# A change to a kernel

A Trainium2 kernel in raw Bass. Each change is traced through the code before it is run; then its result is given, and at the end why.

## The inputs

From the reference program:

~~~python
kernel_name = 'mk_gnn_resnorm_d4_gnn_r64_f63da3'
~~~

The reference program's inputs, by name, type and shape:

~~~text
x: float32 [50000, 128]
src: int32 [25000]
dst: int32 [25000]
edge_attr_64: float32 [25000, 64]
edge_weight: float32 [25000]
L0_gnn_W0: float32 [128, 128]
L0_gnn_b0: float32 [128]
L0_gnn_We: float32 [3, 64, 128]
L0_gnn_be: float32 [3, 128]
L0_gnn_Wg: float32 [3, 128, 512]
L0_gnn_att_src: float32 [3, 4, 128]
L0_gnn_att_dst: float32 [3, 4, 128]
L0_gnn_bg: float32 [3, 128]
L0_gnn_gamma: float32 [3, 128]
L0_gnn_beta: float32 [3, 128]
L1_gnn_W1: float32 [128, 128]
L1_gnn_b1: float32 [128]
L1_gnn_W2: float32 [128, 128]
L1_gnn_b2: float32 [128]
L2_gnn_W: float32 [128, 128]
L2_gnn_b: float32 [128]
L3_gnn_W1: float32 [256, 128]
L3_gnn_b1: float32 [128]
L3_gnn_W2: float32 [256, 128]
L3_gnn_b2: float32 [128]
~~~

## The kernel

This version passes the check below. Parts that the changes do not touch are left out, as marked.

~~~python
from contextlib import ExitStack
import concourse.bass as bass
from concourse import mybir
F32 = mybir.dt.float32
I32 = mybir.dt.int32
ALU = mybir.AluOpType
ACT = mybir.ActivationFunctionType
AX = mybir.AxisListType
P = 128
D = 128
DE = 64
HEADS = 4
# ... lines 13 to 17 left out
ROW = 256
QUAD = P // GB
STEP = QUAD // HEADS
KEY, COEF, SELF, ALPHA = 2, 3, 6, 8
def sizes(n_nodes, n_edges):
    nb = max(-(-n_edges // (P * GB)), -(-(n_nodes + 1) // (2 * P * GB)))
# ... lines 24 to 37 left out
def skewed(eng, total, lag, step, span=2):
    lo = (lag + 1 + span) // 2 * 2
    hi = lo + max(total - lo, 0) // span * span
    def fixed(n):
        step(lambda behind: Batch(0, n - behind, span) if 0 <= n - behind < total else None)
    for n in range(min(lo, total + lag)):
        fixed(n)
    if hi > lo:
        with eng.Fori(0, (hi - lo) // span, 1) as i:
            for u in range(span):
                step(lambda behind: Batch(i, lo + u - behind, span))
    for n in range(hi, total + lag):
        fixed(n)
# ... lines 51 to 53 left out
class Chain:
    def __init__(self, eng, sem, per_turn=0):
        self.eng, self.sem, self.n, self.per_turn, self.turn = eng, sem, 0, per_turn, None
    def begin(self, turn):
        assert self.turn is None or self.n == self.per_turn, (self.n, self.per_turn)
        self.turn, self.n = turn, 0
    def step(self, ins):
        self.n += 1
        ins.then_inc(self.sem, 1)
        self.eng.wait_ge(self.sem, self.turn.count(self.per_turn, self.n) if self.turn else self.n)
# ... lines 64 to 87 left out
    def __init__(self, slots, nodes, rows=None):
        self.slots, self.nodes, self.rows = slots, nodes, rows
def program(nc, io, n_nodes, n_edges):
    nb, n_slots, n_rows_nodes = sizes(n_nodes, n_edges)
    n_tiles = nb * GB
# ... lines 93 to 95 left out
    with ctx:
        def sb(name, shape, dt=F32):
            return ctx.enter_context(nc.sbuf_tensor(name, shape, dt))
# ... lines 99 to 117 left out
        meta = sb("meta", [P, n_tiles, 12])
# ... lines 119 to 149 left out
        node_map = sb("node_map", [P, 2, n_tiles, 4])
        src_map, dst_map = node_map[:, 0, :, :], node_map[:, 1, :, :]
# ... lines 152 to 235 left out
        def edge_structure():
            with ExitStack() as c, Semaphores(nc) as sem:
                def s(name, shape, dt=F32):
                    return c.enter_context(nc.sbuf_tensor(name, shape, dt))
# ... lines 240 to 259 left out
                with nc.Block() as block:
# ... lines 261 to 325 left out
                    def _(dve):
# ... lines 327 to 393 left out
                        st(nc.vector.tensor_copy(parts(meta[:, :, 1]), bank[6][:, 2 * rq:4 * rq].rearrange("p (j q) -> p j q", j=2)))
                        st(nc.vector.memset(val[:, 1, :], 1.0))
                        st(nc.vector.tensor_tensor(val[:, 2, :], tst[:, :], row_no[:, :], ALU.mult))
                        st(nc.vector.tensor_scalar(tail_bound[:, :], tst[:, :], 0.5, 2.0 * FAR, ALU.subtract, ALU.mult))
# ... lines 398 to 402 left out
                        for k in range(2):
                            st(nc.vector.tensor_scalar(parts(dst_map[:, :, 1 + k]),
                                                       bank[2][:, 2 * k * rq:(2 * k + 2) * rq].rearrange("p (j q) -> p j q", j=2),
                                                       1.0, None, ALU.add))
                        st(nc.vector.memset(dst_map[:, :, 3], 1.0))
# ... lines 408 to 412 left out
        def layer_weights(w_first, b_first, beta_col, bias):
            with ExitStack() as c, Semaphores(nc) as sem:
                def s(name, shape, dt=F32):
                    return c.enter_context(nc.sbuf_tensor(name, shape, dt))
# ... lines 417 to 425 left out
                with nc.Block() as block:
# ... lines 427 to 457 left out
                    def _(dve):
                        st = Chain(dve, chain).step
# ... lines 460 to 476 left out
                        st(nc.vector.tensor_tensor(flat_w, flat_w, head_av[:, :].unsqueeze(2).to_broadcast([P, 3 * HEADS, D]),
                                                   ALU.subtract))
# ... lines 479 to 487 left out
                        for l in range(3):
                            st(nc.vector.scalar_tensor_tensor(bias[:, l, 0, :], bias[:, l, 0, :], bias_av[:, l:l + 1], fold[:, l, :],
                                                              ALU.subtract, ALU.subtract))
# ... lines 491 to 495 left out
        def node_chain(w_first, b_first, beta_col, bias):
            n_batches = 2 * nb
            with ExitStack() as c, Semaphores(nc) as sem:
                def s(name, shape, dt=F32):
                    return c.enter_context(nc.sbuf_tensor(name, shape, dt))
# ... lines 501 to 521 left out
                placed, fetched = (ctx.enter_context(nc.semaphore(f"map_{what}")) for what in ("placed", "fetched"))
                b_x, b_rows, b_y, b_t = bank[0], bank[1], bank[2:5], [None, bank[5], bank[6]]
                def node_rows(l, b):
                    return batch_rows(tables[l].nodes, b.batch())
                def flat(t):
                    return t[:, :, :].rearrange("p g d -> p (g d)")
                with nc.Block() as block:
                    @block.sync
                    def _(sp):
# ... lines 531 to 566 left out
                        skewed(sp, n_batches, 12, step, 4)
# ... lines 568 to 573 left out
                    def _(pool):
                        skip = nc.gpsimd.to_reg(n_rows_nodes - 1)
                        def place(t):
                            nc.gpsimd.indirect_dma_start(
                                out=row_map, out_offset=bass.IndirectOffsetOnAxis(ap=slot_node[:, t:t + 1], axis=0),
                                in_=dst_map[:, t, :], in_offset=None, bounds_check=skip, oob_is_err=False).then_inc(placed, 16)
                        def fetch(t):
                            nc.gpsimd.indirect_dma_start(
                                out=src_map[:, t, :], out_offset=None, in_=row_map,
# ... lines 583 to 589 left out
                        def map_step(t):
                            for u in (t, t + 1):
                                if u < n_tiles:
                                    place(u)
                                else:
                                    fetch(u - n_tiles)
                        for n in range(n_batches + 7):
                            if 7 <= n:
                                add_rows(1, n - 7)
                            if n < n_batches:
                                hold(pool, first_made, n - 2)
                                if n == nb:
                                    pool.wait_ge(placed, 16 * n_tiles)
# ... lines 603 to 607 left out
                        pool.wait_ge(fetched, 16 * n_tiles)
                    @block.tensor
                    def _(pe):
# ... lines 611 to 658 left out
                        skewed(pe, n_batches, 7, step, 4)
                    @block.scalar
                    def _(act):
# ... lines 662 to 720 left out
                        skewed(act, n_batches, 10, step, 4)
                    @block.vector
                    def _(dve):
                        def beta_k(l):
                            return beta_w[:, l:l + 1, :].to_broadcast([P, GB, D])
                        def invert(l, b):
                            r = b.half
                            dve.wait_ge(dev_made[l], b.count(1, 1))
                            nc.vector.reciprocal(dev[l][r][:, :], dev[l][r][:, :]).then_inc(inverse[l], 1)
# ... lines 730 to 780 left out
                        def last_invert(b):
                            r = b.half
                            dve.wait_ge(z_dev, b.count(1, 1))
                            nc.vector.reciprocal(dev[3][r][:, :], dev[3][r][:, :]).then_inc(z_inverse, 1)
# ... lines 785 to 835 left out
                        skewed(dve, n_batches, 10, step, 4)
        def first_slots(w_first, b_first, beta_col):
            with ExitStack() as c, Semaphores(nc) as sem:
                def pairs(name, shape=(P, GB * P)):
                    return [c.enter_context(nc.sbuf_tensor(f"{name}{r}", list(shape), F32)) for r in range(2)]
                def fours(name):
                    return [c.enter_context(nc.sbuf_tensor(f"{name}{r}", [P, GB * P], F32)) for r in range(4)]
                xt, hidden = pairs("slot_xt"), pairs("slot_hidden")
                ht, rows, pick, pick_t = (fours(n) for n in ("slot_ht", "slot_rows", "slot_pick", "slot_pick_t"))
                x = [c.enter_context(nc.sbuf_tensor(f"slot_x{r}", [P, GB, D], F32)) for r in range(4)]
                gathered = [ctx.enter_context(nc.semaphore(f"gathered_raw{r}")) for r in range(4)]
                now_key = pairs("now_key", (P, GB))
                scores = [c.enter_context(nc.sbuf_tensor(f"slot_scores{r}", [P, P], F32)) for r in range(4)]
                ea = [c.enter_context(nc.sbuf_tensor(f"slot_ea{r}", [DE, GB * P], F32)) for r in range(4)]
# ... lines 850 to 859 left out
                with nc.Block() as block:
                    @block.sync
                    def _(sp):
                        sp.dma_start(tail_list, dst_row[P - 1:P, :]).then_inc(tails_in, 16)
                        sp.wait_ge(tails_in, 16)
                        for k in range(n_tails):
                            n = min(P, n_tiles - k * P)
# ... lines 867 to 900 left out
                        skewed(sp, nb, 4, step, 4)
# ... lines 902 to 918 left out
                    def _(pe):
# ... lines 920 to 966 left out
                        skewed(pe, nb, 2, step, 64)
                    @block.scalar
                    def _(act):
# ... lines 970 to 994 left out
                        skewed(act, nb, 2, step, 4)
                    @block.vector
                    def _(dve):
                        def step(at):
                            b = at(0)
                            if b:
                                r = b.half
                                t = bass.ds(b.batch() * GB, GB)
                                nc.vector.tensor_copy(now_key[r][:, :], meta[:, t, KEY]).then_inc(key_read, 1)
# ... lines 1004 to 1020 left out
                        skewed(dve, nb, 2, step, 4)
        def edge_scores(l, first, second, t_in, t_mid, t_out, start, end, solo=False):
            n_part, patch = end - start, l and not start
            with ExitStack() as c, Semaphores(nc) as sem:
                def s(name, shape, dt=F32):
                    return c.enter_context(nc.sbuf_tensor(f"{name}_s{l + 3 * solo}", shape, dt))
# ... lines 1027 to 1042 left out
                gathered = [ctx.enter_context(nc.semaphore(f"gathered{l + 3 * solo}_{r}")) for r in range(4)]
                tails_in = ctx.enter_context(nc.semaphore(f"tails_in{l + 3 * solo}"))
# ... lines 1045 to 1067 left out
                with nc.Block() as block:
                    @block.sync
                    def _(sp):
# ... lines 1071 to 1075 left out
                        def load_rows(b, h):
# ... lines 1077 to 1079 left out
                            sp.dma_start(flat(x[h][b.slot]), batch_rows(t_in.nodes, 2 * start + b.twin(h).batch())).then_inc(x_in[h][b.slot], 16)
# ... lines 1081 to 1088 left out
                        def store_middle(b, h):
# ... lines 1090 to 1092 left out
                            sp.dma_start(batch_rows(t_mid.nodes, 2 * start + b.twin(h).batch()), flat(mid[h][b.slot])).then_inc(mid_stored[h][b.slot], 16)
                        def store_rows(b, h):
# ... lines 1095 to 1097 left out
                            sp.dma_start(batch_rows(t_out.nodes, 2 * start + b.twin(h).batch()), flat(z[h][b.slot])).then_inc(z_stored[h][b.slot], 16)
# ... lines 1099 to 1162 left out
                        skewed(sp, n_part, 6 if solo else 5, step_solo if solo else step_two if first else step_one, 4)
# ... lines 1164 to 1171 left out
                    def _(pool):
# ... lines 1173 to 1195 left out
                        if l == 0:
                            nc.gpsimd.tensor_copy(src_row[:, :], src_map[:, :, 0]).then_inc(rows_known, 1)
                            pool.wait_ge(rows_known, 1)
                        if patch:
                            for k in range(n_tails):
                                n = min(P, n_tiles - k * P)
# ... lines 1202 to 1215 left out
                    def _(pe):
# ... lines 1217 to 1342 left out
                        skewed(pe, n_part, 3 if solo else 1 if first else 3, step_solo if solo else step_two if first else step_one, 4)
                    @block.scalar
                    def _(act):
# ... lines 1346 to 1454 left out
                        skewed(act, n_part, 3 if solo else 2, step_solo if solo else step_two if first else step_one, 4)
                    @block.vector
                    def _(dve):
# ... lines 1458 to 1462 left out
                        def difference(b):
# ... lines 1464 to 1467 left out
                            nc.vector.tensor_tensor(flat(delta[r]), flat(src_got[b.slot]), b_spread[:, :],
                                                    ALU.subtract).then_inc(delta_made, 1)
                        def middle(b, h):
# ... lines 1471 to 1491 left out
                        def scale(b, h):
                            n = nth(b, h)
                            dve.wait_ge(z_dev, n.count(1, 1))
                            nc.vector.reciprocal(dev[side(b, h)][:, :], dev[side(b, h)][:, :]).then_inc(z_inverse, 1)
# ... lines 1496 to 1498 left out
                        def step_two(at):
# ... lines 1500 to 1509 left out
                            if b:
                                residual(b, 1)
                                scale(b, 0)
                                middle(b, 1)
                                moments(b, 1)
                            b = at(0)
                            if b:
# ... lines 1517 to 1519 left out
                                middle(b, 0)
# ... lines 1521 to 1541 left out
                        def step_solo(at):
# ... lines 1543 to 1546 left out
                            if b:
                                residual(b, 0)
                                middle(b, 0)
# ... lines 1550 to 1554 left out
                        skewed(dve, n_part, 3 if solo else 2, step_solo if solo else step_two if first else step_one, 4)
        def softmax(layer):
            with ExitStack() as c, Semaphores(nc) as sem:
                lr, sr = (c.enter_context(nc.sbuf_tensor(f"{n}_{layer}", [rq, HEADS, ROW], F32)) for n in ("edge_r", "self_r"))
                inverse = c.enter_context(nc.sbuf_tensor(f"inverse_{layer}", [P, 2, 4 * rq], F32))
                shift = c.enter_context(nc.sbuf_tensor(f"self_shift_{layer}", [P, HEADS], F32))
                ends_made, turned, chain, edge_in, self_in, edge_ready, shift_made, self_spread, self_ready, less_max, edge_exp, self_exp = (
# ... lines 1562 to 1574 stand in the diff
                with nc.Block() as block:
                    @block.sync
                    def _(sp):
# ... lines 1578 to 1582 left out
                    def _(pool):
                        if layer == 0:
                            pool.wait_ge(ew_out, 1)
                        pool.wait_ge(edge_in, 32)
# ... lines 1587 to 1605 stand in the diff
                                st(nc.gpsimd.tensor_tensor(meta[:, :, SELF + k], dst_map[:, :, 1 + k], dst_map[:, :, 1 + k], ALU.mult))
                            st(nc.gpsimd.tensor_tensor(coef[0], coef[0], w_part[:, :], ALU.mult))
                    @block.scalar
                    def _(act):
                        if layer == 0:
                            act.wait_ge(ew_turned, 1)
                            for k in range(3):
                                ins = nc.scalar.copy(ew_rows[:, k, :], bank[4 + k][0:rq, 0:ROW])
                            ins.then_inc(ew_out, 1)
# ... lines 1615 to 1617 left out
                            ins = nc.scalar.activation(sr[:, h, :], seg_f[:, h, :], ACT.Identity, bias=shift[0:rq, h:h + 1])
                        ins.then_inc(self_ready, 1)
                        act.wait_ge(less_max, 1)
# ... lines 1621 to 1626 stand in the diff
                            pe.wait_ge(ew_ready, 2)
                            nc.tensor.matmul(bank[7][:, 0:3], ones[:, :], ew_sum[:, 0:3], start=True, stop=True)
                            for k in range(3):
# ... lines 1630 to 1632 left out
                            ins.then_inc(ew_turned, 1)
# ... lines 1634 to 1649 left out
                    def _(dve):
                        ch = Chain(dve, chain)
                        st = ch.step
                        if layer == 0:
                            nc.vector.tensor_reduce(ew_sum[:, 0:3], ew[:, :, :], AX.X, ALU.add).then_inc(ew_ready, 1)
                            dve.wait_ge(ew_ready, 1)
                            for k in range(3):
                                ins = nc.vector.tensor_scalar(ew[:, k, :], ew[:, k, :], be1[:, k:k + 1], None, ALU.add)
                            ins.then_inc(ew_ready, 1)
# ... lines 1659 to 1664 stand in the diff
                        dve.wait_ge(self_in, 32)
                        st(nc.vector.tensor_tensor(sr[:, :, :], sr[:, :, :], tail_bound[:, :].unsqueeze(1).to_broadcast([rq, HEADS, ROW]),
                                                   ALU.min))
# ... lines 1668 to 1670 left out
                        for h in range(HEADS):
                            c_h = att_shift[0:rq, layer, h:h + 1]
                            ins = nc.vector.scalar_tensor_tensor(lr[:, h, :], seg_f[:, h, :], c_h, lr[:, h, :], ALU.subtract, ALU.add)
# ... lines 1674 to 1679 left out
                        nc.vector.tensor_tensor(lr[:, :, :], lr[:, :, :], seg_f[:, :, :], ALU.subtract).then_inc(less_max, 1)
                        nc.vector.tensor_tensor(sr[:, :, :], sr[:, :, :], seg_f[:, :, :], ALU.subtract).then_inc(less_max, 1)
# ... lines 1682 to 1687 left out
                        for k in range(2):
                            dve.wait_ge(sum_turned, k + 1)
                            st(nc.vector.reciprocal(inverse[:, k, :], bank[4 + k][:, 0:4 * rq]))
                            for h in (2 * k, 2 * k + 1):
                                o = (h % 2) * 2 * rq
                                st(nc.vector.tensor_tensor(meta[:, :, ALPHA + h].rearrange("p (q j) -> p j q", j=2),
                                                           bank[2 + k][:, o:o + 2 * rq].rearrange("p (j q) -> p j q", j=2),
                                                           inverse[:, k, o:o + 2 * rq].rearrange("p (j q) -> p j q", j=2), ALU.mult))
        def carry(dve, b, sems, tails, flags, carried, sums, dve_pace):
# ... lines 1697 to 1704 left out
            nc.vector.tensor_tensor(carried[r][:, :, :], flags[:, :, 0:2], t[:, 0:GB].unsqueeze(2).to_broadcast([P, GB, 2]),
# ... lines 1706 to 1708 left out
        def attend(l):
            last = l == 2
            with ExitStack() as c, Semaphores(nc) as sem:
                def s(name, shape, dt=F32):
                    return c.enter_context(nc.sbuf_tensor(f"{name}_m{l}", shape, dt))
# ... lines 1714 to 1718 left out
                part, half_sum, agg = (pairs(n) for n in ("part", "half_sum", "agg"))
# ... lines 1720 to 1743 left out
                with nc.Block() as block:
                    @block.sync
                    def _(sp):
# ... lines 1747 to 1812 left out
                        skewed(sp, nb, 6 if last else 7, step_last if last else step, 4)
# ... lines 1814 to 1822 left out
                    def _(pool):
                        def step(at):
                            b = at(0)
                            if b:
                                r = b.half
                                pool.wait_ge(m_made, b.count(4, 4))
                                nc.gpsimd.tensor_tensor(flat(part[r]), flat(part[r]), flat(half_sum[r]), ALU.add).then_inc(parts_added, 1)
# ... lines 1830 to 1835 left out
                        if last:
                            for b in range(nb):
# ... lines 1838 to 1842 left out
                                nc.gpsimd.tensor_tensor(flat(part[r]), flat(part[r]), flat(half_sum[r]), ALU.add).then_inc(parts_added, 1)
                                raw_rows(b, (2, 3))
                        else:
                            skewed(pool, nb, 0, step, 4)
                    @block.tensor
                    def _(pe):
# ... lines 1849 to 1854 left out
                        def sum_edges(b):
# ... lines 1856 to 1859 left out
                            for k in range(GB):
                                ins = nc.tensor.matmul(b_sum[r][:, k * P:(k + 1) * P], part[r][:, k, :], pick[b.slot][:, k, :],
# ... lines 1862 to 1932 left out
                        skewed(pe, nb, 2 if last else 5, step_last if last else step, 4)
                    @block.scalar
                    def _(act):
                        nc.scalar.activation(warm[:, :], eps[:, :], ACT.Sqrt)
                        def weigh(b, k):
                            r = b.half
                            if k == 0:
                                hold(act, carry_added, b.count(1, -1))
                                nc.scalar.copy(now[r][:, :, :], meta[:, bass.ds(b.batch() * GB, GB), :]).then_inc(now_read, 1)
# ... lines 1942 to 1944 left out
                            nc.scalar.activation(part[r][:, k, :], b_h[k % n_h][:, 0:D], ACT.Copy, scale=now[r][:, k, ALPHA:ALPHA + 1])
# ... lines 1946 to 2030 left out
                        skewed(act, nb, 3 if last else 5, step_last if last else step, 4)
                    @block.vector
                    def _(dve):
                        nc.vector.memset(tails[1][:, :], 0.0).then_inc(tails_zero, 1)
                        dve.wait_ge(tails_zero, 1)
                        def combine_heads(b, k):
# ... lines 2037 to 2039 left out
                            for to, j in ((part[r][:, k, :], 2), (half_sum[r][:, k, :], 3)):
# ... lines 2041 to 2043 left out
                        def layer_norm(b):
# ... lines 2045 to 2047 left out
                            nc.vector.reciprocal(dev[r][:, :], dev[r][:, :]).then_inc(inverse, 1)
# ... lines 2049 to 2063 left out
                        def finish(b):
# ... lines 2065 to 2071 left out
                            else:
                                nc.vector.scalar_tensor_tensor(to[:, :, :], to[:, :, :], 0.0,
                                                               beta_w[:, l + 1:l + 2, :].to_broadcast([P, GB, D]), ALU.max,
# ... lines 2075 to 2086 left out
                        def scale(b):
                            r = b.half
                            dve.wait_ge(z_dev_made, b.count(1, 1))
                            nc.vector.reciprocal(z_dev[r][:, :], z_dev[r][:, :]).then_inc(z_inverse, 1)
# ... lines 2091 to 2146 left out
                        skewed(dve, nb, 3 if last else 4, step_last if last else step, 4)
        def convolve(n, mode, norm, t_in, t_out, t_res, weights, bias_io, nodes=None):
            sage, placing = mode == "sage", t_out is final
            m = 2 if sage else int(mode[3])
            with ExitStack() as c, Semaphores(nc) as sem:
                def s(name, shape, dt=F32):
                    return c.enter_context(nc.sbuf_tensor(f"{name}_c{n}", shape, dt))
# ... lines 2154 to 2161 left out
                gathered = [ctx.enter_context(nc.semaphore(f"gathered_c{n}_{r}")) for r in range(4)]
                placed = [ctx.enter_context(nc.semaphore(f"placed_c{n}_{r}")) for r in range(4)]
# ... lines 2164 to 2171 left out
                if nodes:
                    from_rows, mid_rows, out_rows, first, second, offset = nodes
# ... lines 2174 to 2184 left out
                def even(b):
                    return nodes and b and b.slot % 2 == 0
                b_sum, b_own, b_y = bank[0:2], bank[2:4], bank[4:6]
                finished = z_made if norm else z_read
                def flat(t):
                    return t[:, :, :].rearrange("p g d -> p (g d)")
                with nc.Block() as block:
                    @block.sync
                    def _(sp):
# ... lines 2194 to 2196 left out
                        if nodes:
# ... lines 2198 to 2201 left out
                        def load_nodes(b):
# ... lines 2203 to 2205 left out
                            sp.dma_start(flat(nx[r]), batch_rows(from_rows.nodes, b.batch() + offset)).then_inc(nx_in[r], 16)
                        def store_node_middle(b):
# ... lines 2208 to 2210 left out
                            sp.dma_start(batch_rows(mid_rows.nodes, b.batch() + offset), flat(nmid[r])).then_inc(nmid_stored[r], 16)
                        def store_nodes(b):
# ... lines 2213 to 2215 left out
                            sp.dma_start(batch_rows(out_rows.nodes, b.batch() + offset), flat(nz[r])).then_inc(nz_stored[r], 16)
# ... lines 2217 to 2231 left out
                        def step(at):
                            b = at(0)
                            if b:
                                load_own(b)
# ... lines 2236 to 2254 stand in the diff
                                sp.wait_ge(nz_stored[r], 16 * ((n_own + 1 - r) // 2))
                        if not placing:
                            for r in range(4):
# ... lines 2258 to 2283 left out
                    def _(pe):
                        pe.wait_ge(w_in, 16 * n_w)
                        if nodes:
# ... lines 2287 to 2292 left out
                        def sum_edges(b):
# ... lines 2294 to 2297 left out
                            for k in range(GB):
                                ins = nc.tensor.matmul(b_sum[r][:, k * P:(k + 1) * P], got[b.slot][:, k, :], pick[r][:, k, :],
                                                       start=k == 0, stop=sage, skip_group_check=True)
                            ins.then_inc(summed, 1)
                        def add_own(b):
                            r = b.half
                            pe.wait_ge(x_in[b.slot], b.ring4(16))
                            if sage:
# ... lines 2306 to 2315 left out
                        def product(b):
# ... lines 2317 to 2319 left out
                            for k in range(GB):
                                ins = nc.tensor.matmul(b_y[r][:, k * D:(k + 1) * D], agg[r][:, k, :], ws[0][:, :],
                                                       start=False, stop=True, skip_group_check=True)
                                if sage:
# ... lines 2324 to 2341 left out
                        def node_product(b):
                            pe.wait_ge(n_bias, b.ring(1))
                            for g in range(GB):
                                ins = nc.tensor.matmul(b_node[:, g * D:(g + 1) * D], nht[:, g, :], nw2[:, :],
# ... lines 2346 to 2358 stand in the diff
                            b = at(1)
                            if b:
                                sum_edges(b)
                            node_steps(at)
# ... lines 2363 to 2368 stand in the diff
                            if b:
                                add_own(b)
                        def step_gcn_norm(at):
# ... lines 2372 to 2380 left out
                        def step_sage_relu(at):
                            b = at(1)
                            if b:
                                add_own(b)
                                sum_edges(b)
                            node_steps(at)
# ... lines 2387 to 2392 stand in the diff
                            b = at(3)
                            if b:
                                product(b)
                            b = at(0)
                            if b:
                                add_own(b)
                            b = at(1)
# ... lines 2400 to 2408 stand in the diff
                        act.wait_ge(banks_open, 3 if nodes else 2)
                        def set_bias(b):
                            hold(act, z_read, b.count(1, -1))
                            nc.scalar.copy(b_y[b.half][:, :], bias[:, :]).then_inc(bias_set, 1)
                        def diagonals(b):
                            r = b.half
                            nc.scalar.copy(now_own[r][:, :, :], meta[:, bass.ds(b.batch() * GB, GB), :]).then_inc(own_read, 1)
                            act.wait_ge(own_read, b.count(1, 1))
                            hold(act, own_added, b.count(1, -1))
                            for k in range(GB):
                                ins = nc.scalar.activation(own[r][:, k, :], ident[:, :], ACT.Copy,
                                                           scale=now_own[r][:, k, SELF + m:SELF + m + 1])
                            ins.then_inc(own_made, 1)
                        def sums_out(b):
# ... lines 2423 to 2425 left out
                            if sage:
# ... lines 2427 to 2447 left out
                        def node_middle_out(b):
                            r = b.slot // 2
                            act.wait_ge(nmid_turned, b.ring(1))
                            hold(act, nmid_stored[r], b.ring4(16, -16))
                            nc.scalar.copy(flat(nmid[r]), b_turn[:, :]).then_inc(nmid_made, 1)
                            hold(act, nz_read, b.ring(1, -1))
                            nc.scalar.copy(b_node[:, :], nb2[:, :]).then_inc(n_bias, 1)
# ... lines 2455 to 2459 left out
                        def node_normalise(b):
                            r = b.slot // 2
                            act.wait_ge(nz_scaled, b.ring(1))
                            for g in range(GB):
                                ins = nc.scalar.activation(nz[r][:, g, :], nz[r][:, g, :], ACT.Identity,
# ... lines 2465 to 2480 stand in the diff
                            b = at(0)
# ... lines 2482 to 2492 stand in the diff
                            b = at(4)
                            if b:
# ... lines 2495 to 2505 left out
                        def step_sage_norm(at):
# ... lines 2507 to 2514 left out
                            if b:
                                normalise(b)
# ... lines 2517 to 2523 stand in the diff
                        dve.wait_ge(tails_zero, 1)
                        def build(b):
                            r = b.half
                            nc.vector.tensor_copy(now[r][:, :, :], meta[:, bass.ds(b.batch() * GB, GB), :]).then_inc(now_read, 1)
                            dve.wait_ge(now_read, b.count(1, 1))
                            hold(dve, summed, b.count(1, -1))
                            for k in range(GB):
                                ins = nc.vector.tensor_scalar(pick[r][:, k, :], iota[:, :], now[r][:, k, KEY:KEY + 1],
                                                              now[r][:, k, COEF + m:COEF + m + 1], ALU.is_equal, ALU.mult)
                            ins.then_inc(pick_made, 1)
                        def residual(b):
# ... lines 2535 to 2540 left out
                            if not norm:
# ... lines 2542 to 2558 left out
                        def scale(b):
                            r = b.half
                            dve.wait_ge(z_dev, b.count(1, 1))
                            nc.vector.reciprocal(dev[r][:, :], dev[r][:, :]).then_inc(z_inverse, 1)
# ... lines 2563 to 2585 left out
                        def node_scale(b):
                            r = b.slot // 2
                            dve.wait_ge(nz_dev, b.ring(1))
                            nc.vector.reciprocal(ndev[r][:, :], ndev[r][:, :]).then_inc(nz_inverse, 1)
# ... lines 2590 to 2592 left out
                        def step_relu(at):
                            b = at(0)
                            if b:
                                build(b)
# ... lines 2597 to 2609 stand in the diff
                        def step_gcn_norm(at):
                            b = at(2)
                            if b:
# ... lines 2613 to 2621 left out
                        def step_sage_norm(at):
# ... lines 2623 to 2634 left out
                            b = at(3)
                            if b:
                                residual(b)
# ... lines 2638 to 2644 stand in the diff
        early_x = raw_early.enter_context(nc.sbuf_tensor("early_x", [P, early_from[2], D], F32))
        gathered_early, dst_in = (ctx.enter_context(nc.semaphore(x)) for x in ("gathered_early", "dst_in"))
        edge_structure()
        first = ExitStack()
        with first:
            w_first = first.enter_context(nc.sbuf_tensor("w_first", [P, D], F32))
            b_first = first.enter_context(nc.sbuf_tensor("b_first", [P, 2], F32))
            beta_col = first.enter_context(nc.sbuf_tensor("beta_col", [P, 3], F32))
            with ExitStack() as rows_first:
                bias = rows_first.enter_context(nc.sbuf_tensor("bias", [P, 3, GB, D], F32))
# ... lines 2655 to 2658 left out
        edge_scores(0, (io["L1_gnn_W1"], io["c_L1_gnn_b1"]), (io["L1_gnn_W2"], io["b_L1_gnn_b2"]), t[3], t[4], t[5], 0, nb)
        softmax(0)
        attend(0)
# ... lines 2662 to 2677 stand in the diff
    import concourse.bacc as _bacc
    from concourse import mybir as _mybir
    from concourse.bass_utils import run_bass_kernel_spmd as _run
    a = {k: _np.asarray(v) for k, v in inputs.items()}
    n_nodes, n_edges = a["x"].shape[0], a["src"].shape[0]
    nb, n_slots, n_rows_nodes = sizes(n_nodes, n_edges)
    assert n_rows_nodes > n_nodes
    rq, n_tiles = n_slots // ROW, n_slots // P
# ... lines 2686 to 2689 left out
    def part(v):
        return _np.ascontiguousarray(_np.moveaxis(v.reshape((n_tiles, P) + v.shape[1:]), 0, 1))
# ... lines 2692 to 2700 left out
    io = {
        "x": padded(a["x"], n_rows_nodes),
        "dst3": _np.stack([around[:-2], around[1:-1], around[2:]]).reshape(3, rq, ROW),
        "w_rows": w.reshape(rq, ROW), "w_part": part(w), "row_no": row_no.reshape(rq, ROW), "src_part": part(src), "dst_part": part(dst),
# ... lines 2705 to 2716 left out
        "L1_gnn_W1": _np.ascontiguousarray(a["L1_gnn_W1"].T), "L1_gnn_W2": _np.ascontiguousarray(a["L1_gnn_W2"].T),
        "L2_gnn_W": a["L2_gnn_W"], "L3_gnn_W1": a["L3_gnn_W1"], "L3_gnn_W2": a["L3_gnn_W2"],
# ... lines 2719 to 2731 left out
~~~

## The check

Each version is built for the chip and then run in the instruction-level simulator with its race detector on. The run must end, and the outputs must be finite and agree with the reference within bounds. A version can fail by a data race, a semaphore race, a deadlock, NaN or inf, wrong values, a read of memory that it has not written, or a refusal by the build. The simulator fills memory that was never written with NaN and refuses most reads of bytes that still belong to an earlier tile.

## Change 1, to the kernel above

~~~diff
--- before.py
+++ after.py
@@ -1562,13 +1562,12 @@
                     sem(x) for x in ("ends_made", "turned", "chain", "edge_in", "self_in", "edge_ready", "shift_made", "self_spread",
                                      "self_ready", "less_max", "edge_exp", "self_exp"))
                 summed, edge_turned, sum_turned = (sem(x) for x in ("summed", "edge_turned", "sum_turned"))
+                deg, pos_deg, w_deg = node_map[:, :, :, 1:3], node_map[:, :, :, 3], node_map[:, :, :, 1]
+                coef = [meta[:, :, COEF + k] for k in range(3)]
+                ew_ready, ew_turned, ew_out, coef_chain, degrees, roots, inverses = (sem(x) for x in (
+                    "ew_ready", "ew_turned", "ew_out", "coef_chain", "degrees", "roots", "inverses"))
                 if layer == 0:
-                    powers = c.enter_context(nc.sbuf_tensor("powers", [P, 2], F32))
                     ew_sum = c.enter_context(nc.sbuf_tensor("ew_sum", [P, 4], F32))
-                    ew_ready, ew_turned, ew_out, coef_chain = (sem(x) for x in (
-                        "ew_ready", "ew_turned", "ew_out", "coef_chain"))
-                    deg, pos_deg, w_deg = node_map[:, :, :, 1:3], node_map[:, :, :, 3], node_map[:, :, :, 1]
-                    coef = [meta[:, :, COEF + k] for k in range(3)]
                 def head_columns(h, j):
                     at = ((h % 2) * 2 + j) * rq
                     return slice(at, at + rq)
@@ -1587,19 +1586,15 @@
                         for h in range(HEADS):
                             ins = nc.gpsimd.tensor_tensor(lr[:, h, :], lr[:, h, :], ew_rows[:, layer, :], ALU.add)
                         ins.then_inc(edge_ready, 1)
+                        st = Chain(pool, coef_chain).step
                         if layer == 0:
-                            st = Chain(pool, coef_chain).step
-                            st(nc.gpsimd.memset(powers[:, 0:1], -1.0))
-                            st(nc.gpsimd.memset(powers[:, 1:2], -0.5))
                             st(nc.gpsimd.tensor_scalar(coef[2], dst_map[:, :, 2], 1.0, 1.0, ALU.subtract, ALU.max))
-                            st(nc.gpsimd.tensor_tensor(coef[2], coef[2], powers[:, 0:1].to_broadcast([P, n_tiles]), ALU.pow))
                             st(nc.gpsimd.tensor_scalar(pos_deg, w_deg, 0.0, None, ALU.is_gt))
                             st(nc.gpsimd.tensor_tensor(w_deg, w_deg, pos_deg, ALU.mult))
                             st(nc.gpsimd.tensor_scalar(w_deg, w_deg, 1.0, None, ALU.add))
-                            st(nc.gpsimd.tensor_tensor(w_deg, w_deg, pos_deg, ALU.subtract))
-                            for part in (src_map, dst_map):
-                                for k in range(2):
-                                    st(nc.gpsimd.tensor_tensor(part[:, :, 1 + k], part[:, :, 1 + k], powers[:, 1:2].to_broadcast([P, n_tiles]), ALU.pow))
+                            nc.gpsimd.tensor_tensor(w_deg, w_deg, pos_deg, ALU.subtract).then_inc(degrees, 1)
+                        if layer == 2:
+                            pool.wait_ge(inverses, 1)
                             st(nc.gpsimd.tensor_tensor(w_deg, w_deg, pos_deg, ALU.mult))
                             for k in range(2):
                                 st(nc.gpsimd.tensor_tensor(coef[k], src_map[:, :, 1 + k], dst_map[:, :, 1 + k], ALU.mult))
@@ -1621,6 +1616,9 @@
                         nc.scalar.activation(lr[:, :, :], lr[:, :, :], ACT.Exp).then_inc(edge_exp, 1)
                         act.wait_ge(less_max, 2)
                         nc.scalar.activation(sr[:, :, :], sr[:, :, :], ACT.Exp).then_inc(self_exp, 1)
+                        if layer == 0:
+                            act.wait_ge(degrees, 1)
+                            nc.scalar.sqrt(deg, deg).then_inc(roots, 1)
                     @block.tensor
                     def _(pe):
                         if layer == 0:
@@ -1659,6 +1657,13 @@
                             dve.wait_ge(ew_turned, 1)
                             st(nc.vector.scalar_tensor_tensor(ew_mean[:, :], bank[7][:, 0:3], 1.0 / n_edges, be1[:, :],
                                                               ALU.mult, ALU.add))
+                        if layer == 1:
+                            nc.vector.reciprocal(coef[2], coef[2])
+                            nc.vector.reciprocal(dst_map[:, :, 1], dst_map[:, :, 1])
+                            nc.vector.reciprocal(dst_map[:, :, 2], dst_map[:, :, 2])
+                        if layer == 2:
+                            nc.vector.reciprocal(src_map[:, :, 1], src_map[:, :, 1])
+                            nc.vector.reciprocal(src_map[:, :, 2], src_map[:, :, 2]).then_inc(inverses, 1)
                         nc.vector.scalar_tensor_tensor(shift[:, :], att_shift[:, layer, :], -1.0,
                                                        ew_mean[:, layer:layer + 1].to_broadcast([P, HEADS]),
                                                        ALU.mult, ALU.add).then_inc(shift_made, 1)
@@ -2236,19 +2241,19 @@
                             b = at(1)
                             if b and norm:
                                 load_residual(b)
-                            b = at(3)
+                            b = at(0)
                             if even(b):
                                 load_nodes(b)
                             b = at(6 if norm else 4)
                             if b and not placing:
                                 store(b)
-                            b = at(6)
+                            b = at(4)
                             if even(b):
                                 store_node_middle(b)
-                            b = at(9)
+                            b = at(7)
                             if even(b):
                                 store_nodes(b)
-                        skewed(sp, nb, 9 if nodes else 6 if norm else 4, step, 4)
+                        skewed(sp, nb, 7 if nodes else 6 if norm else 4, step, 4)
                         if nodes:
                             for r in range(2):
                                 sp.wait_ge(nmid_stored[r], 16 * ((n_own + 1 - r) // 2))
@@ -2346,13 +2351,13 @@
                                                        start=False, stop=True, skip_group_check=True)
                             ins.then_inc(ny_made, 1)
                         def node_steps(at):
-                            b = at(4)
+                            b = at(2)
                             if even(b):
                                 node_middle(b)
-                            b = at(5)
+                            b = at(3)
                             if even(b):
                                 node_product(b)
-                            b = at(3)
+                            b = at(1)
                             if even(b):
                                 node_hidden(b)
                         def step_gcn_relu(at):
@@ -2363,6 +2368,7 @@
                             b = at(2)
                             if b:
                                 product(b)
+                            b = at(0)
                             if even(b):
                                 node_turn(b)
                             b = at(1)
@@ -2387,6 +2393,7 @@
                             b = at(2)
                             if b:
                                 product(b)
+                            b = at(0)
                             if even(b):
                                 node_turn(b)
                         def step_sage_norm(at):
@@ -2400,9 +2407,9 @@
                             if b:
                                 sum_edges(b)
                         if sage:
-                            skewed(pe, nb, 5 if nodes else 3 if norm else 2, step_sage_norm if norm else step_sage_relu, 4)
+                            skewed(pe, nb, 3 if nodes or norm else 2, step_sage_norm if norm else step_sage_relu, 4)
                         else:
-                            skewed(pe, nb, 5 if nodes else 2, step_gcn_norm if norm else step_gcn_relu, 4)
+                            skewed(pe, nb, 3 if nodes else 2, step_gcn_norm if norm else step_gcn_relu, 4)
                     @block.scalar
                     def _(act):
                         nc.scalar.activation(warm[:, :], eps[:, :], ACT.Sqrt)
@@ -2465,16 +2472,16 @@
                                                            bias=nshift[r][:, g:g + 1], scale=ndev[r][:, g:g + 1])
                             ins.then_inc(nz_made, 1)
                         def node_steps(at):
-                            b = at(3)
+                            b = at(1)
                             if even(b):
                                 node_relu(b)
+                            b = at(2)
+                            if even(b):
+                                node_middle_out(b)
                             b = at(4)
                             if even(b):
-                                node_middle_out(b)
-                            b = at(6)
-                            if even(b):
                                 node_deviation(b)
-                            b = at(7)
+                            b = at(5)
                             if even(b):
                                 node_normalise(b)
                         def step_relu(at):
@@ -2482,11 +2489,11 @@
                             if b and not sage:
                                 diagonals(b)
                             node_steps(at)
-                            b = at(2 if sage else 1)
+                            b = at(2 if sage and not nodes else 1)
                             if b:
                                 set_bias(b)
                                 sums_out(b)
-                            b = at(2)
+                            b = at(0)
                             if even(b):
                                 node_turned(b)
                         def step_gcn_norm(at):
@@ -2517,7 +2524,7 @@
                         if norm:
                             skewed(act, nb, 4, step_sage_norm if sage else step_gcn_norm, 4)
                         else:
-                            skewed(act, nb, 7 if nodes else 2 if sage else 1, step_relu, 4)
+                            skewed(act, nb, 5 if nodes else 2 if sage else 1, step_relu, 4)
                     @block.vector
                     def _(dve):
                         nc.vector.memset(tails[1][:, :], 0.0).then_inc(tails_zero, 1)
@@ -2597,13 +2604,13 @@
                             b = at(1)
                             if b:
                                 carry_over(b)
-                            b = at(6)
+                            b = at(4)
                             if even(b):
                                 node_scale(b)
                             b = at(2)
                             if b:
                                 residual(b)
-                            b = at(5)
+                            b = at(3)
                             if even(b):
                                 node_residual(b)
                                 node_moments(b)
@@ -2638,7 +2645,7 @@
                         if norm:
                             skewed(dve, nb, 4 if sage else 3, step_sage_norm if sage else step_gcn_norm, 4)
                         else:
-                            skewed(dve, nb, 6 if nodes else 2, step_relu, 4)
+                            skewed(dve, nb, 4 if nodes else 2, step_relu, 4)
         t = tables + [final]
         early_from = (36, 64, 64)
         raw_early = ExitStack()
@@ -2662,16 +2669,15 @@
         edge_scores(1, None, (io["L2_gnn_W"], io["b_L2_gnn_b"]), t[5], None, t[6], 0, nb)
         softmax(1)
         attend(1)
-        middle = (nb + 1) // 2
+        spare = nb // 2 * 2 + 1
         third = (t[6], t[7], t[8], (io["L3_gnn_W1"][0:D, :], io["c_L3_gnn_b1"]), (io["L3_gnn_W2"][0:D, :], io["b_L3_gnn_b2"]))
-        edge_scores(2, third[3], third[4], *third[0:3], 0, middle)
-        edge_scores(2, third[3], third[4], *third[0:3], middle, nb, True)
+        edge_scores(2, third[3], third[4], *third[0:3], 0, nb, True)
         softmax(2)
         attend(2)
-        convolve(0, "gcn0", False, t[3], t[4], None, (io["L1_gnn_W1"],), io["b_L1_gnn_b1"], third + (2 * (nb - middle) + 1,))
+        convolve(0, "gcn0", False, t[3], t[4], None, (io["L1_gnn_W1"],), io["b_L1_gnn_b1"], third + (spare,))
         convolve(1, "gcn0", True, t[4], t[5], t[3], (io["L1_gnn_W2"],), io["b_L1_gnn_b2"])
         convolve(2, "gcn1", True, t[5], t[6], t[5], (io["L2_gnn_W"],), io["b_L2_gnn_b"])
-        convolve(3, "sage", False, t[6], t[7], None, (io["L3_gnn_W1"][D:, :], io["L3_gnn_W1"][0:D, :]), io["b_L3_gnn_b1"])
+        convolve(3, "sage", False, t[6], t[7], None, (io["L3_gnn_W1"][D:, :], io["L3_gnn_W1"][0:D, :]), io["b_L3_gnn_b1"], third + (1,))
         convolve(4, "sage", True, t[7], t[8], t[6], (io["L3_gnn_W2"][D:, :], io["L3_gnn_W2"][0:D, :]), io["b_L3_gnn_b2"])
 def kernel(**inputs):
     import numpy as _np
~~~

### Trace

1. The hunks in order.
- H1 (softmax head): `deg`, `pos_deg`, `w_deg`, `coef` and the semaphores are defined for every layer; new `degrees`, `roots`, `inverses`; tile `powers` is removed.
- H2 (pool): the `pow` steps go; layer 0 ends with an increment of `degrees`; the products into `coef`, `meta[SELF]` and `w_deg` move to layer 2 behind `inverses`.
- H3 (act): in layer 0, a wait on `degrees` and `nc.scalar.sqrt(deg, deg)` over `node_map[:, :, :, 1:3]`, incrementing `roots`.
- H4 (dve): three in-place reciprocals in layer 1, two in layer 2, the last incrementing `inverses`.
- H5 (convolve sp): node lags 3, 6, 9 become 0, 4, 7; skew 7.
- H6 to H9 (pe): node lags 4, 5, 3 become 2, 3, 1; `node_turn` at 0; skew 3.
- H10, H11 (act): node lags 1, 2, 4, 5; `node_turned` at 0; `set_bias` and `sums_out` at 1 for sage with nodes; skew 5.
- H12, H13 (dve): node lags 4 and 3; skew 4.
- H14: one solo `edge_scores(2, ..., 0, nb, True)`; node work goes to `convolve(0)` with offset `spare` and to `convolve(3)` with offset 1.

2. H2 and H3, layer 0. `coef[2]` is computed from `dst_map[:, :, 2]` in a chained step, which waits for completion. The last subtract follows three further chained steps and increments `degrees` to 1. The sqrt overwrites `dst_map[:, :, 2]` only after `act.wait_ge(degrees, 1)`, so the pool read is finished. The argument is w·pos + 1 − pos, positive, in column 1, and count + 1 in column 2. `dst_map` columns 1 and 2 are written in `edge_structure`; `src_map` is filled by `fetch`. `roots` has no waiter, and the next reader sits in a later block. Whether `nc.scalar.sqrt` takes this four-dimensional view the Trainium skill does not say.

3. H4, neighbours on DVE. Could the unchained reciprocals race each other? In layer 1 they touch `meta[:, :, 5]` (COEF + 2), `node_map[:, 1, :, 1]` and `node_map[:, 1, :, 2]`: three disjoint element sets, each read and written by one instruction. The following instruction writes `shift`; later ones write `meta[:, :, ALPHA + h]`, columns 8 to 11. No overlap arises. `attend(1)` copies all of `meta`, but in another block.

4. H4 against H2 in layer 2. `inverses` is attached to the second reciprocal only. The pool then reads `w_deg`, which includes `src_map[:, :, 1]`, written by the first. The Trainium skill, "PSUM — Partial Sum Buffer", states that the VectorE queue is a strict FIFO and that an update attached to an engine instruction fires at its completion; the two writes run through one in-order pipe, so the wait covers both. Values: 1/sqrt(deg) equals the former power −0.5 and 1/x the former power −1. `coef` and `SELF` are consumed by `build` and `diagonals` in `convolve`, all after `softmax(2)`. The arithmetic agrees.

5. H14, who writes what `edge_scores(2)` reads. The solo call with start 0 loads `t_in.nodes` = `t[6].nodes` at `2 * start + b.twin(h).batch()` and stores into `t[7]`, `t[8]`. `step_solo` prints only h = 0 calls, so it covers half of the 2·nb node batches. In the passing code the two-sided call covers `middle` steps, the solo call nb − middle steps, and the rest went to `convolve(0)`. `Batch.twin` and `batch_rows` are left out, so the even and odd split is inferred. `patch = l and not start` is now true together with `solo`, a pair the passing code never ran; its lines are left out.

6. H14, node coverage. Node steps run for `even(b)`, batch 0, 2, 4, ..., at row batch `b.batch() + offset`. Passing offset: 2(nb − middle) + 1; solo stored 2·middle + even numbers, leaving the odd batches from 2·middle + 1. For even nb both expressions give nb + 1. New: solo covers 0, 2, ..., 2nb − 2. With nb = 8, `spare` = 9: `convolve(0)` covers 9, 11, 13, 15 and `convolve(3)` covers 1, 3, 5, 7. All 16 batches are covered once. With odd nb = 9, `spare` = 9, and `even(b)` decides the count. `t[6].nodes` is not visibly rewritten between: `convolve` stores go through `store(b)`, left out, to `t_out`, and the passing code already pairs `t_out` slots with node rows. In `convolve(3)`, `t_in` is `t[6]`, `t_out` is `t[7]`, while node work writes `t[7].nodes` and `t[8].nodes`. Does `convolve(3)` read `t[7].nodes`? Its inputs are `t[6]`; the reader `convolve(4)` comes later. Whether slot stores and node stores share DRAM rows is not printed.

7. H5 to H13, the node pipeline by step number for batch 0. SP loads at step 0; PE `node_turn` at 0; ACT `node_turned` at 0; PE `node_hidden` at 1; ACT `node_relu` at 1; PE `node_middle` at 2; ACT `node_middle_out` at 2; PE `node_product` at 3 (waits `n_bias`, raised at ACT step 2); DVE `node_residual`, `node_moments` at 3; ACT deviation at 4, DVE scale at 4; ACT normalise at 5; SP stores at 4 and 7. Every compute lag is the old one minus 2. `node_middle_out` for batch 2 at step 4 holds on `nz_read` of batch 0, raised at DVE step 3, and on `nmid_stored` for batch b − 4, stored at b's step 0. The skews 7, 3, 5, 4 equal the largest lags. The stage order holds.

8. Does the shift close a cycle with the edge pipeline in `step_gcn_relu`? PE step n: `sum_edges(n-1)`, node steps, `product(n-2)`, `node_turn(n)`, `add_own(n-1)`. ACT step n: `diagonals(n)`, node steps, `set_bias(n-1)`, `sums_out(n-1)`, `node_turned(n)`. A shift by 2 keeps parity, so the relative placing is that of the passing code. The load moved from lag 3 to lag 0, one step earlier relative to `node_turn` than before; its reuse hold on `nx[r]` is left out. With two buffers, the load of batch 4 at SP step 4 needs batch 0 read; if `node_residual` reads `nx`, that is DVE step 3, which needs only SP steps up to 3 and PE step 3. No cycle appears.

9. `step_sage_relu` with nodes, first use. PE step n: `add_own(n-1)`, `sum_edges(n-1)`, node steps, `product(n-2)`, `node_turn(n)`. ACT step n: node steps, `set_bias(n-1)`, `sums_out(n-1)`, `node_turned(n)`. `set_bias(n-1)` holds on `z_read` for batch n − 3 (`count(1, -1)` is the batch two back), from DVE `residual` at step n − 1, after PE `product(n-3)` at step n − 1, which needs ACT step n − 2. `b_y[half]` is thereby free. At n = 1: ACT `node_relu(0)` needs PE `node_hidden(0)` at step 1, after `sum_edges(0)`, needing of DVE only `build(0)`. At n = 2: PE `node_middle(0)` needs ACT step 1, then `product(0)` needs `sums_out(0)` from ACT step 1 and DVE `carry_over(0)`. At n = 3: `node_product(0)` needs ACT step 2, done before `sums_out(1)`. All waits point backward. The bank assignment of `b_node` and `b_turn` against the sage use of `b_own`, and the SBUF total with node buffers, are left out.

10. Weighing. No fault follows from the printed lines: the degree arithmetic matches, coverage of node batches is complete for even nb, and the pipelines have no cycle. The riskiest new accesses are the pool read of `src_map[:, :, 1]` in layer 2, closed by `pool.wait_ge(inverses, 1)`, and the in-place sqrt, closed by `act.wait_ge(degrees, 1)`. Open risks lie in the unprinted sage-with-nodes buffers, solo with `patch`, and a detector that might not credit the single increment to both reciprocals. The forecast is a pass.

Verdict before the run: it passes the check (chance of passing: 57 in 100).

### Result

The version read memory that it had not written, or went out of bounds.

~~~text
RuntimeError: Attempt to read data for sbuf tensor meta (id: 13) accessed memory that's partially uninitialized
~~~

## Trying a fix

The message says that a read of `meta` touched elements that no instruction had written. Its 12 columns hold COEF at 3 to 5, SELF at 6 and 7, ALPHA at 8 to 11. `weigh` in `attend` copies every column into `now[r]`. In the passing code the pool wrote columns 3 to 7 in `softmax(0)`. H2 leaves only `coef[2]`, column 5, in layer 0 and moves `coef[0]`, `coef[1]` and both SELF columns to layer 2. So `attend(0)` copies columns 3, 4, 6 and 7 unwritten, and `attend(1)` would too. The repair can give them defined bytes before `attend(0)`. Zeroing them in `softmax(0)` serves every whole-row copy; narrowing the copy would depend on left-out uses of `now`. The copies in `convolve` follow `softmax(2)` and need nothing.

~~~diff
--- before.py
+++ after.py
@@ -1589,4 +1589,7 @@
                         st = Chain(pool, coef_chain).step
                         if layer == 0:
+                            for k in range(2):
+                                st(nc.gpsimd.memset(coef[k], 0.0))
+                                st(nc.gpsimd.memset(meta[:, :, SELF + k], 0.0))
                             st(nc.gpsimd.tensor_scalar(coef[2], dst_map[:, :, 2], 1.0, 1.0, ALU.subtract, ALU.max))
                             st(nc.gpsimd.tensor_scalar(pos_deg, w_deg, 0.0, None, ALU.is_gt))
~~~

The four chained memsets write columns 3, 4, 6 and 7 in the block before `attend(0)`, so both early attends copy defined bytes; layer 2 then overwrites the zeros before `convolve` uses them. The pool wrote these same columns in this block in the passing code, beside the DVE's ALPHA columns, so no new overlap arises, and no space is added. The remaining risk is a fault hidden so far: solo with `patch`, or sage with node buffers. A pass is somewhat likelier than not. Chance of passing: 73 in 100.

The patched version passed the check.

The run confirms that defined bytes in columns 3, 4, 6 and 7 satisfy the check, and that no second fault stops the rest of the change there; the patched version was not run on a chip. The four memsets likely only quiet the check: `softmax(2)` overwrites the zeros, and the printed use of `now` in `attend` takes an ALPHA column. They keep the whole change and add four chained pool steps in layer 0. Other uses of `now` in `attend` may stand in lines left out, so that no value from these columns is used there is inferred.

## Why change 1 failed

The rule that decides the case is the check's own: a ScalarE copy that covers unwritten SBUF bytes is refused, whether or not the values are used. Before the change, the products under `if layer == 0` protected the whole-row copy, because they ran in `softmax(0)`, ahead of `attend(0)`. The printed use of `now` in `attend` takes only an ALPHA column, so likely only the checker objects, and a chip would copy stale bytes that go unused (not run).

The trace in hindsight. Step 3 met the same copy one layer later and dismissed it: "`attend(1)` copies all of `meta`, but in another block." It tested the copy only for ordering and never asked whether every column was written, nor looked at `attend(0)`, which comes first.

Step 4 then said "`coef` and `SELF` are consumed by `build` and `diagonals` in `convolve`, all after `softmax(2)`." That holds for use of the values but omits two earlier readers, since the copy in `weigh` spans the last axis with `:`. Step 1 had already noted that these writes "move to layer 2". Listing the 12 columns against the call order `softmax(0)`, `attend(0)` would have exposed the gap.

Step 7's "`nmid_stored` for batch b − 4, stored at b's step 0" holds: with lag 4, that store falls at SP step b, which is b's step 0. Step 10's "No fault follows from the printed lines" is false: the moved products and the whole-row copy are both printed. The code behind its open risks is unchanged in the patched version, so none of them failed the check. Step 1's labels run one short: the diff has 15 hunks, since the act part of `convolve` has three.

To carry over. When a change moves the write of some columns of a shared tile to a later phase, list every read of that tile between the old and the new place, including whole-row copies that never use those columns, and confirm that each byte they cover already has a writer.
